# A change to a kernel

A Trainium2 kernel in Tile. Each change is traced through the code before it is run; then its result is given, and at the end why.

## The inputs

From the reference program:

~~~python
kernel_name = 'mk_adj_resnorm_d2_adj_512_7a4ee6'
def setup_inputs(seed: int = 0):
    np.random.seed(seed)
    _w = jnp.asarray
    def _rec_inputs():
        import jax
        import jax.numpy as jnp
        _gk = jax.random.key(seed)
        x = -0.0002928 + 1 * jax.random.normal(jax.random.fold_in(_gk, 1), (128, 128, 512), jnp.float32)
        _a = jax.random.bernoulli(jax.random.fold_in(_gk, 2), 0.125, (128, 128))
        _af = _a.astype(jnp.float32)
        adj = _af
        return x, adj
    x, adj = _rec_inputs()
    def _L0_gnn_setup():
        import jax, jax.numpy as jnp
        import numpy as np
        B, N, D, H = (4, 2048, 512, 8)
        HD = D // H
        key = jax.random.key(seed)
        ks = jax.random.split(key, 10)
        x = jax.random.normal(ks[0], (B, N, D), dtype=jnp.float32)
        adj = (jax.random.uniform(ks[1], (N, N)) < 0.1).astype(jnp.float32)
        s = 1.0 / np.sqrt(D)
        Wq = jax.random.normal(ks[2], (D, D), dtype=jnp.float32) * s
        Wk = jax.random.normal(ks[3], (D, D), dtype=jnp.float32) * s
        Wv = jax.random.normal(ks[4], (D, D), dtype=jnp.float32) * s
        Wo = jax.random.normal(ks[5], (D, D), dtype=jnp.float32) * s
        bq = jnp.zeros((D,), jnp.float32)
        bk = jnp.zeros((D,), jnp.float32)
        bv = jnp.zeros((D,), jnp.float32)
        bo = jnp.zeros((D,), jnp.float32)
        return {'x': x, 'adj': adj, 'Wq': Wq, 'bq': bq, 'Wk': Wk, 'bk': bk, 'Wv': Wv, 'bv': bv, 'Wo': Wo, 'bo': bo}
    _L0_gnn_all = _L0_gnn_setup()
    _L0_gnn_in = {k: v for k, v in _L0_gnn_all.items() if k in ('Wq', 'bq', 'Wk', 'bk', 'Wv', 'bv', 'Wo', 'bo', )}
    del _L0_gnn_all
    def _L1_gnn_setup():
        import jax, jax.numpy as jnp
        import numpy as np
        ALPHA = 0.2
        key = jax.random.key(seed)
        k0, k1, k2, k3 = jax.random.split(key, 4)
        B, N, C, F = (64, 1024, 512, 512)
        x = jax.random.normal(k0, (B, N, C), dtype=jnp.float32)
        W = jax.random.normal(k1, (C, F), dtype=jnp.float32) * (1.414 / np.sqrt(C + F))
        a = jax.random.normal(k2, (2 * F, 1), dtype=jnp.float32) * (1.414 / np.sqrt(2 * F + 1))
        beta = jnp.ones((1,), dtype=jnp.float32)
        mask = (jax.random.uniform(k3, (N, N)) < 0.3).astype(jnp.float32)
        return {'x': x, 'W': W, 'a': a, 'beta': beta, 'mask': mask}
    _L1_gnn_all = _L1_gnn_setup()
    _L1_gnn_in = {k: v for k, v in _L1_gnn_all.items() if k in ('W', 'a', 'beta', )}
    del _L1_gnn_all
    return {
        "x": x,
        "adj": adj,
        "L0_gnn_Wq": _L0_gnn_in["Wq"],
        "L0_gnn_bq": _L0_gnn_in["bq"],
        "L0_gnn_Wk": _L0_gnn_in["Wk"],
        "L0_gnn_bk": _L0_gnn_in["bk"],
        "L0_gnn_Wv": _L0_gnn_in["Wv"],
        "L0_gnn_bv": _L0_gnn_in["bv"],
        "L0_gnn_Wo": _L0_gnn_in["Wo"],
        "L0_gnn_bo": _L0_gnn_in["bo"],
        "L1_gnn_W": _L1_gnn_in["W"],
        "L1_gnn_a": _L1_gnn_in["a"],
        "L1_gnn_beta": _L1_gnn_in["beta"],
    }
~~~

## The kernel

This version passes the check below.

~~~python
from contextlib import ExitStack
import concourse.bass as bass
import concourse.tile as tile
from concourse import mybir
from concourse.masks import make_identity
from concourse._compat import with_exitstack
F32 = mybir.dt.float32
AF = mybir.ActivationFunctionType
ALU = mybir.AluOpType
AX = mybir.AxisListType
P = 128
Q = 32
EPS = 1e-5
ALPHA = 0.2
NEG = 1000000000.0
@with_exitstack
def gnn_two_layers(
    ctx: ExitStack,
    tc: tile.TileContext,
    x: bass.AP,
    adj: bass.AP,
    wq: bass.AP,
    bq: bass.AP,
    wk: bass.AP,
    bk: bass.AP,
    wv: bass.AP,
    bv: bass.AP,
    wo: bass.AP,
    bo: bass.AP,
    w1: bass.AP,
    a1: bass.AP,
    beta: bass.AP,
    out: bass.AP,
):
    nc = tc.nc
    B, N, D = x.shape
    H = 8
    HD = D // H
    NC = D // P
    HP = H // 2
    G = 2
    NG = B // G
    HF = D // 2
    SCALE = 1.0 / HD**0.5
    assert N == P and NC == 2 * G and HP == NC
    cpool = ctx.enter_context(tc.tile_pool(name="const", bufs=1))
    grp = ctx.enter_context(tc.tile_pool(name="grp", bufs=2))
    wk2 = ctx.enter_context(tc.tile_pool(name="wk2", bufs=2))
    st = ctx.enter_context(tc.tile_pool(name="st", bufs=3))
    ps_mm = ctx.enter_context(tc.tile_pool(name="ps_mm", bufs=4, space=bass.MemoryType.PSUM))
    ps_tr = ctx.enter_context(tc.tile_pool(name="ps_tr", bufs=2, space=bass.MemoryType.PSUM))
    ps_sc = ctx.enter_context(tc.tile_pool(name="ps_sc", bufs=1, space=bass.MemoryType.PSUM))
    def load_blocks(g):
        t = grp.tile([P, G, 4, P], F32, tag="xb", name=f"xblk_{g}", bufs=3)
        for a in range(4):
            nc.sync.dma_start(
                out=t[a * Q : (a + 1) * Q].rearrange("r t b d -> r (t b) d"),
                in_=x[g * G : (g + 1) * G, :, a * P : (a + 1) * P].rearrange(
                    "t (b r) d -> r (t b) d", r=Q
                ),
            )
        return t
    def load_x(b):
        t = wk2.tile([P, D], F32, tag="x", name=f"x_{b}", bufs=5)
        nc.sync.dma_start(out=t, in_=x[b])
        return t
    def turned(name):
        return cpool.tile([P, NC, D], F32, tag=name, name=name)
    def load_turned(t, src, cols):
        for a in range(4):
            nc.sync.dma_start(
                out=t[a * Q : (a + 1) * Q, :, cols],
                in_=src[a * P : (a + 1) * P, cols].rearrange("(m c) f -> c m f", c=Q),
            )
    def broadcast(pool, src, n, name):
        t = pool.tile([P, n], F32, tag=name, name=name)
        nc.scalar.dma_start(out=t, in_=src.rearrange("(o n) -> o n", o=1).broadcast_to([P, n]))
        return t
    def column(src, name):
        t = cpool.tile([P, NC], F32, tag=name, name=name)
        nc.scalar.dma_start(out=t, in_=src.rearrange("(c p) -> p c", p=P))
        return t
    wv_sb, wq_sb, wk_sb = turned("wv_sb"), turned("wq_sb"), turned("wk_sb")
    xblk = {0: load_blocks(0)}
    for half in range(2):
        cols = slice(half * HF, (half + 1) * HF)
        load_turned(wq_sb, wq, cols)
        load_turned(wk_sb, wk, cols)
        if half == 0:
            bq_c = column(bq, "bq_c")
            bk_c = column(bk, "bk_c")
    load_turned(wv_sb, wv, slice(0, D))
    adj_sb = cpool.tile([P, N], F32, tag="adj_sb", name="adj_sb")
    nc.scalar.dma_start(out=adj_sb, in_=adj)
    xblk[1] = load_blocks(1)
    xn = {0: load_x(0)}
    bo_b = broadcast(cpool, bo, D, "bo_b")
    bv_c = column(bv, "bv_c")
    beta_b = broadcast(cpool, beta, 1, "beta_b")
    a_b = broadcast(grp, a1.rearrange("f o -> (f o)"), 2 * D, "xb0")
    wo_sb = cpool.tile([P, NC, D], F32, tag="wo_sb", name="wo_sb")
    nc.sync.dma_start(out=wo_sb, in_=wo.rearrange("(c p) f -> p c f", p=P))
    w1_sb = cpool.tile([P, NC, D], F32, tag="w1_sb", name="w1_sb")
    nc.sync.dma_start(out=w1_sb, in_=w1.rearrange("(c p) f -> p c f", p=P))
    ident = cpool.tile([P, P], F32, tag="ident", name="ident")
    make_identity(nc, ident)
    mhalf = cpool.tile([P, 1], F32, tag="mhalf", name="mhalf")
    nc.gpsimd.memset(mhalf, -0.5)
    amask = cpool.tile([P, N], F32, tag="amask", name="amask")
    nc.vector.tensor_scalar(amask, adj_sb, 1.0, NEG, ALU.subtract, ALU.mult)
    beta_i = cpool.tile([P, P], F32, tag="beta_i", name="beta_i")
    nc.vector.tensor_scalar(beta_i, ident, beta_b, None, ALU.mult)
    wa_row = [cpool.tile([P, D], F32, tag=f"wa_row{j}", name=f"wa_row{j}") for j in range(2)]
    wa_col = cpool.tile([P, 2, NC], F32, tag="wa_col", name="wa_col")
    def wa_columns():
        for j in range(2):
            for c in range(NC):
                t = wk2.tile([P, D], F32, tag="u", name=f"wa_t_{j}_{c}")
                nc.vector.scalar_tensor_tensor(
                    t, w1_sb[:, c, :], 1.0, a_b[:, j * D : (j + 1) * D], ALU.mult, ALU.mult,
                    accum_out=wa_col[:, j, c : c + 1],
                )
    def wa_rows():
        for j in range(2):
            pt = ps_tr.tile([P, NC, P], F32, tag="tr", name=f"pwa_{j}")
            for c in range(NC):
                nc.tensor.transpose(
                    pt[:, c, :], wa_col[:, j, c : c + 1].broadcast_to([P, P]), ident
                )
            mean = st.tile([P, 1], F32, tag="wm", name=f"wa_mean_{j}")
            row = wa_row[j]
            nc.vector.tensor_copy(row, pt.rearrange("p c n -> p (c n)"))
            nc.vector.reduce_sum(mean, row, axis=AX.X)
            nc.vector.tensor_scalar(mean, mean, 1.0 / D, None, ALU.mult)
            nc.vector.tensor_scalar(row, row, mean, None, ALU.subtract)
    xT, qT, kT, vb = {}, {}, {}, {}
    def turn_x(g, t):
        if t == 0:
            xT[g] = grp.tile([P, NC, G * N], F32, tag="xT", name=f"xT_{g}")
        nc.vector.transpose(
            xT[g][:, :, t * N : (t + 1) * N].rearrange("p m (b r) -> p b m r", r=Q),
            xblk[g][:, t].rearrange("p b (m c) -> p b m c", c=Q),
        )
    def stage_a_v(b):
        g, i = divmod(b, G)
        pv = ps_mm.tile([P, D], F32, tag="mm", name=f"pv_{b}")
        for c in range(NC):
            nc.tensor.matmul(
                pv, xT[g][:, c, i * N : (i + 1) * N], wv_sb[:, c, :],
                start=(c == 0), stop=(c == NC - 1),
            )
        t = wk2.tile([P, D], F32, tag="v", name=f"v_{b}", bufs=3)
        nc.scalar.copy(t, pv)
        vb[b] = t
    def stage_a_qk(g, i, w_sb, b_c, tiles, name):
        if i == 0:
            tiles[g] = grp.tile([P, NC, G * N], F32, tag=name, name=f"{name}_{g}")
        pq = ps_mm.tile([P, 2, G * N], F32, tag="mm", name=f"p{name}_{g}_{i}")
        for k in range(2):
            m = 2 * i + k
            for c in range(NC):
                nc.tensor.matmul(
                    pq[:, k, :], w_sb[:, c, m * P : (m + 1) * P], xT[g][:, c, :],
                    start=(c == 0), stop=(c == NC - 1),
                )
        dst = tiles[g][:, 2 * i : 2 * i + 2, :]
        bias = b_c[:, 2 * i : 2 * i + 2]
        nc.vector.tensor_tensor(
            dst, pq, bias.rearrange("p (m o) -> p m o", o=1).broadcast_to([P, 2, G * N]), ALU.add
        )
    attn, xr = {}, {}
    def stage_b_scores(b):
        g, i = divmod(b, G)
        psc = ps_sc.tile([P, 2, HP, N], F32, tag="sc", name=f"psc_{b}")
        rows = slice(i * N, (i + 1) * N)
        for m in range(HP):
            for j in range(2):
                feats = slice(j * HD, (j + 1) * HD)
                nc.tensor.matmul(
                    psc[:, j, m, :], qT[g][feats, m, rows], kT[g][feats, m, rows],
                    start=True, stop=True,
                )
        return psc
    def stage_b_softmax(b, psc):
        s = wk2.tile([P, H, N], F32, tag="s", name=f"s_{b}")
        nc.vector.scalar_tensor_tensor(
            s, psc.rearrange("p j m n -> p (j m) n"), SCALE,
            amask.rearrange("p (o n) -> p o n", o=1).broadcast_to([P, H, N]),
            ALU.mult, ALU.add,
        )
        nmax = st.tile([P, H], F32, tag="nmax", name=f"nmax_{b}")
        nc.vector.tensor_reduce(nmax, s, AX.X, ALU.max, negate=True)
        rsum = st.tile([P, H], F32, tag="rsum", name=f"rsum_{b}")
        for h in range(H):
            nc.scalar.activation(
                s[:, h, :], s[:, h, :], AF.Exp, bias=nmax[:, h : h + 1],
                accum_out=rsum[:, h : h + 1],
            )
        rinv = st.tile([P, H], F32, tag="rinv", name=f"rinv_{b}")
        nc.vector.reciprocal(rinv, rsum)
        nc.gpsimd.tensor_tensor(
            s, s, rinv.rearrange("p (h o) -> p h o", o=1).broadcast_to([P, H, N]), ALU.mult
        )
        attn[b] = s
        r = wk2.tile([P, D], F32, tag="xr", name=f"xr_{b}", bufs=2)
        nc.gpsimd.tensor_tensor(r, xn.pop(b), bo_b, ALU.add)
        xr[b] = r
    attnT, oT, x1 = {}, {}, {}
    def stage_c_transpose(b, half):
        if half == 0:
            attnT[b] = wk2.tile([P, H, N], F32, tag="attnT", name=f"attnT_{b}")
        pt = ps_tr.tile([P, HP, N], F32, tag="tr", name=f"pat_{b}_{half}")
        for m in range(HP):
            nc.tensor.transpose(pt[:, m, :], attn[b][:, half * HP + m, :], ident)
        dst = attnT[b][:, half * HP : (half + 1) * HP, :]
        if half == 0:
            nc.scalar.copy(dst, pt)
        else:
            nc.vector.tensor_copy(dst, pt)
            del attn[b]
    def stage_c_av(b):
        po = ps_mm.tile([P, NC, N], F32, tag="mm", name=f"po_{b}")
        for m in range(HP):
            for j in range(2):
                h = 2 * m + j
                nc.tensor.matmul(
                    po[j * HD : (j + 1) * HD, m, :],
                    vb[b][:, h * HD : (h + 1) * HD],
                    attnT[b][:, j * HP + m, :],
                    start=True, stop=True,
                )
        t = wk2.tile([P, NC, N], F32, tag="oT", name=f"oT_{b}")
        nc.vector.tensor_tensor(
            t, po, bv_c.rearrange("p (m o) -> p m o", o=1).broadcast_to([P, NC, N]), ALU.add
        )
        oT[b] = t
        del attnT[b], vb[b]
    def rstd_of(src, name):
        stats = st.tile([P, nc.vector.BN_STATS_DIM], F32, tag="stats", name=f"stats_{name}")
        nc.vector.bn_stats(stats, src)
        mv = st.tile([P, nc.vector.BN_AGGR_DIM], F32, tag="mv", name=f"mv_{name}")
        nc.vector.bn_aggr(mv, stats)
        ve = st.tile([P, 1], F32, tag="ve", name=f"ve_{name}")
        nc.vector.tensor_scalar(ve, mv[:, 1:2], EPS, None, ALU.add)
        rstd = st.tile([P, 1], F32, tag="rstd", name=f"rstd_{name}")
        nc.gpsimd.tensor_tensor(rstd, ve, mhalf, ALU.pow)
        return mv, rstd
    def stage_c_out(b):
        pw = ps_mm.tile([P, D], F32, tag="mm", name=f"pw_{b}")
        for c in range(NC):
            nc.tensor.matmul(
                pw, oT[b][:, c, :], wo_sb[:, c, :], start=(c == 0), stop=(c == NC - 1)
            )
        y = wk2.tile([P, D], F32, tag="y", name=f"y_{b}")
        nc.vector.tensor_tensor(y, pw, xr[b], ALU.add)
        mv, rstd = rstd_of(y, f"c{b}")
        s12 = st.tile([P, 2], F32, tag="s12", name=f"s12_{b}")
        for j in (1, 0):
            z = wk2.tile([P, D], F32, tag="u", name=f"ya_{b}_{j}")
            nc.vector.scalar_tensor_tensor(
                z, y, 1.0, wa_row[j], ALU.mult, ALU.mult, accum_out=s12[:, j : j + 1]
            )
        nc.vector.tensor_scalar(s12, s12, rstd, None, ALU.mult)
        att[b] = s12
        t = wk2.tile([P, D], F32, tag="x1", name=f"x1_{b}", bufs=4)
        nc.vector.tensor_scalar(t, y, mv[:, 0:1], rstd, ALU.subtract, ALU.mult)
        x1[b] = t
        del oT[b], xr[b]
    att, zT = {}, {}
    def stage_d_softmax(b):
        s12 = att.pop(b)
        s1 = s12[:, 0:1]
        pb = ps_tr.tile([P, N], F32, tag="tr", name=f"pb_{b}")
        nc.tensor.transpose(pb, s12[:, 1:2].broadcast_to([P, P]), ident)
        v = wk2.tile([P, N], F32, tag="ev", name=f"ev_{b}")
        nc.vector.scalar_tensor_tensor(v, pb, s1, adj_sb, ALU.add, ALU.mult)
        e = wk2.tile([P, N], F32, tag="ee", name=f"ee_{b}")
        nc.vector.scalar_tensor_tensor(e, v, ALPHA, v, ALU.mult, ALU.max)
        nmax = st.tile([P, 1], F32, tag="emax", name=f"emax_{b}")
        nc.vector.tensor_reduce(nmax, e, AX.X, ALU.max, negate=True)
        rsum = st.tile([P, 1], F32, tag="esum", name=f"esum_{b}")
        nc.scalar.activation(e, e, AF.Exp, bias=nmax, accum_out=rsum)
        rinv = st.tile([P, 1], F32, tag="einv", name=f"einv_{b}")
        nc.vector.reciprocal(rinv, rsum)
        t = wk2.tile([P, N], F32, tag="att", name=f"att_{b}")
        nc.vector.scalar_tensor_tensor(t, e, rinv, beta_i, ALU.mult, ALU.add)
        att[b] = t
    def stage_f_transpose(b):
        pt = ps_tr.tile([P, N], F32, tag="tr", name=f"pat1_{b}")
        nc.tensor.transpose(pt, att.pop(b), ident)
        t = wk2.tile([P, N], F32, tag="attT1", name=f"attT1_{b}")
        nc.vector.tensor_copy(t, pt)
        att[b] = t
    def stage_f_aggregate(b):
        pz = ps_mm.tile([P, NC, N], F32, tag="mm", name=f"pz_{b}")
        t = att.pop(b)
        for c in range(NC):
            nc.tensor.matmul(
                pz[:, c, :], x1[b][:, c * P : (c + 1) * P], t, start=True, stop=True
            )
        zT[b] = wk2.tile([P, NC, N], F32, tag="zT", name=f"zT_{b}")
        nc.scalar.copy(zT[b], pz)
    def stage_f_out(b):
        py = ps_mm.tile([P, D], F32, tag="mm", name=f"py_{b}")
        z = zT.pop(b)
        for c in range(NC):
            nc.tensor.matmul(
                py, z[:, c, :], w1_sb[:, c, :], start=(c == 0), stop=(c == NC - 1)
            )
        ex = wk2.tile([P, D], F32, tag="ex", name=f"ex_{b}")
        nc.scalar.activation(ex, py, AF.Exp)
        u = wk2.tile([P, D], F32, tag="u", name=f"u_{b}")
        nc.vector.scalar_tensor_tensor(u, py, 0.0, x1.pop(b), ALU.max, ALU.add)
        nc.vector.scalar_tensor_tensor(u, ex, 1.0, u, ALU.min, ALU.add)
        mv, rstd = rstd_of(u, f"f{b}")
        nmr = st.tile([P, 1], F32, tag="nmr", name=f"nmr_{b}")
        nc.vector.scalar_tensor_tensor(nmr, mv[:, 0:1], -1.0, rstd, ALU.mult, ALU.mult)
        o = wk2.tile([P, D], F32, tag="o", name=f"o_{b}")
        nc.scalar.activation(o, u, AF.Identity, bias=nmr, scale=rstd)
        nc.sync.dma_start(out=out[b], in_=o)
    def step(b):
        g, i = divmod(b + 1, G)
        a, s = g < NG, 0 <= b < B
        c, d = 0 <= b - 1 < B, 0 <= b - 2 < B
        if i == 0 and g + 2 < NG:
            xblk[g + 2] = load_blocks(g + 2)
        if b >= 0 and b + 1 < B:
            xn[b + 1] = load_x(b + 1)
        if a:
            stage_a_qk(g, i, wq_sb, bq_c, qT, "qT")
        if d:
            stage_d_softmax(b - 2)
        if c:
            stage_c_transpose(b - 1, 0)
        if a:
            stage_a_qk(g, i, wk_sb, bk_c, kT, "kT")
        if g + 1 < NG:
            turn_x(g + 1, i)
        if c:
            stage_c_transpose(b - 1, 1)
        if d:
            stage_f_transpose(b - 2)
        if c:
            stage_c_av(b - 1)
        if s:
            psc = stage_b_scores(b)
        if d:
            stage_f_aggregate(b - 2)
        if s:
            stage_b_softmax(b, psc)
            stage_a_v(b)
        if b == 0:
            wa_columns()
        if b == 1:
            wa_rows()
        if c:
            stage_c_out(b - 1)
        if d:
            stage_f_out(b - 2)
    with tc.manual_schedule(engines={mybir.EngineType.PE}):
        for t in range(G):
            turn_x(0, t)
        for b in range(-1, B + 2):
            step(b)
_INS = [
    "x", "adj", "L0_gnn_Wq", "L0_gnn_bq", "L0_gnn_Wk", "L0_gnn_bk", "L0_gnn_Wv", "L0_gnn_bv",
    "L0_gnn_Wo", "L0_gnn_bo", "L1_gnn_W", "L1_gnn_a", "L1_gnn_beta",
]
_OUTS = [((128, 128, 512), "float32")]
def kernel(**inputs):
    import numpy as _np
    import concourse.bacc as _bacc
    import concourse.tile as _tile
    from concourse import mybir as _mybir
    from concourse.bass_utils import run_bass_kernel_spmd as _run
    nc = _bacc.Bacc("TRN2", target_bir_lowering=False, num_devices=1)
    arrays, args = {}, []
    for name in _INS:
        a = _np.ascontiguousarray(inputs[name])
        arrays[f"in_{name}_dram"] = a
        args.append(nc.dram_tensor(f"in_{name}_dram", a.shape, _mybir.dt.from_np(a.dtype), kind="ExternalInput").ap())
    for i, (shape, dtype) in enumerate(_OUTS):
        dt = _mybir.dt.from_np(_np.dtype(dtype))
        args.append(nc.dram_tensor(f"out_{i}_dram", shape, dt, kind="ExternalOutput").ap())
    with _tile.TileContext(nc) as tc:
        gnn_two_layers(tc, *args)
    r = _run(nc, [arrays], core_ids=[0])
    got = tuple(r.results[0][f"out_{i}_dram"] for i in range(len(_OUTS)))
    return got[0]
~~~

## The check

Each version is built for the chip and then run in the instruction-level simulator with its race detector on. The run must end, and the outputs must be finite and agree with the reference within bounds. A version can fail by a data race, a semaphore race, a deadlock, NaN or inf, wrong values, a read of memory that it has not written, or a refusal by the build. The simulator fills memory that was never written with NaN and refuses most reads of bytes that still belong to an earlier tile. Tile gives a tile its slot at its first write; tiles of one tag take their slots in the order in which the code first writes them, while other ready work may be reordered; a deadlock over slots is found when the kernel is built.

## Change 1, to the kernel above

~~~diff
--- before.py
+++ after.py
@@ -13,6 +13,7 @@
 EPS = 1e-5
 ALPHA = 0.2
 NEG = 1000000000.0
+STEP = 41.0
 @with_exitstack
 def gnn_two_layers(
     ctx: ExitStack,
@@ -48,10 +49,10 @@
     wk2 = ctx.enter_context(tc.tile_pool(name="wk2", bufs=2))
     st = ctx.enter_context(tc.tile_pool(name="st", bufs=3))
     ps_mm = ctx.enter_context(tc.tile_pool(name="ps_mm", bufs=4, space=bass.MemoryType.PSUM))
-    ps_tr = ctx.enter_context(tc.tile_pool(name="ps_tr", bufs=2, space=bass.MemoryType.PSUM))
-    ps_sc = ctx.enter_context(tc.tile_pool(name="ps_sc", bufs=1, space=bass.MemoryType.PSUM))
+    ps_sc = ctx.enter_context(tc.tile_pool(name="ps_sc", bufs=2, space=bass.MemoryType.PSUM))
+    scr = ctx.enter_context(tc.tile_pool(name="scr", bufs=4, space=bass.MemoryType.DRAM))
     def load_blocks(g):
-        t = grp.tile([P, G, 4, P], F32, tag="xb", name=f"xblk_{g}", bufs=3)
+        t = grp.tile([P, G, 4, P], F32, tag="xb", name=f"xblk_{g}", bufs=2)
         for a in range(4):
             nc.sync.dma_start(
                 out=t[a * Q : (a + 1) * Q].rearrange("r t b d -> r (t b) d"),
@@ -61,7 +62,7 @@
             )
         return t
     def load_x(b):
-        t = wk2.tile([P, D], F32, tag="x", name=f"x_{b}", bufs=5)
+        t = wk2.tile([P, D], F32, tag="x", name=f"x_{b}", bufs=4)
         nc.sync.dma_start(out=t, in_=x[b])
         return t
     def turned(name):
@@ -93,7 +94,7 @@
     adj_sb = cpool.tile([P, N], F32, tag="adj_sb", name="adj_sb")
     nc.scalar.dma_start(out=adj_sb, in_=adj)
     xblk[1] = load_blocks(1)
-    xn = {0: load_x(0)}
+    xn = {b: load_x(b) for b in range(G)}
     bo_b = broadcast(cpool, bo, D, "bo_b")
     bv_c = column(bv, "bv_c")
     beta_b = broadcast(cpool, beta, 1, "beta_b")
@@ -104,7 +105,7 @@
     nc.sync.dma_start(out=w1_sb, in_=w1.rearrange("(c p) f -> p c f", p=P))
     ident = cpool.tile([P, P], F32, tag="ident", name="ident")
     make_identity(nc, ident)
-    mhalf = cpool.tile([P, 1], F32, tag="mhalf", name="mhalf")
+    mhalf = cpool.tile([P, G], F32, tag="mhalf", name="mhalf")
     nc.gpsimd.memset(mhalf, -0.5)
     amask = cpool.tile([P, N], F32, tag="amask", name="amask")
     nc.vector.tensor_scalar(amask, adj_sb, 1.0, NEG, ALU.subtract, ALU.mult)
@@ -122,7 +123,7 @@
                 )
     def wa_rows():
         for j in range(2):
-            pt = ps_tr.tile([P, NC, P], F32, tag="tr", name=f"pwa_{j}")
+            pt = ps_mm.tile([P, NC, P], F32, tag="mm", name=f"pwa_{j}")
             for c in range(NC):
                 nc.tensor.transpose(
                     pt[:, c, :], wa_col[:, j, c : c + 1].broadcast_to([P, P]), ident
@@ -133,7 +134,7 @@
             nc.vector.reduce_sum(mean, row, axis=AX.X)
             nc.vector.tensor_scalar(mean, mean, 1.0 / D, None, ALU.mult)
             nc.vector.tensor_scalar(row, row, mean, None, ALU.subtract)
-    xT, qT, kT, vb = {}, {}, {}, {}
+    xT, qT, kT, pqk, vb, pv = {}, {}, {}, {}, {}, {}
     def turn_x(g, t):
         if t == 0:
             xT[g] = grp.tile([P, NC, G * N], F32, tag="xT", name=f"xT_{g}")
@@ -141,227 +142,299 @@
             xT[g][:, :, t * N : (t + 1) * N].rearrange("p m (b r) -> p b m r", r=Q),
             xblk[g][:, t].rearrange("p b (m c) -> p b m c", c=Q),
         )
-    def stage_a_v(b):
-        g, i = divmod(b, G)
-        pv = ps_mm.tile([P, D], F32, tag="mm", name=f"pv_{b}")
+    def qk_chunk(g, m, w_sb, name):
+        if m % 2 == 0:
+            pqk[name, m // 2] = ps_mm.tile([P, 2, G * N], F32, tag="mm", name=f"p{name}_{g}_{m}")
         for c in range(NC):
             nc.tensor.matmul(
-                pv, xT[g][:, c, i * N : (i + 1) * N], wv_sb[:, c, :],
+                pqk[name, m // 2][:, m % 2, :], w_sb[:, c, m * P : (m + 1) * P], xT[g][:, c, :],
                 start=(c == 0), stop=(c == NC - 1),
             )
-        t = wk2.tile([P, D], F32, tag="v", name=f"v_{b}", bufs=3)
-        nc.scalar.copy(t, pv)
-        vb[b] = t
-    def stage_a_qk(g, i, w_sb, b_c, tiles, name):
-        if i == 0:
+    def qk_evict(g, m, tiles, b_c, name):
+        if m == 0:
             tiles[g] = grp.tile([P, NC, G * N], F32, tag=name, name=f"{name}_{g}")
-        pq = ps_mm.tile([P, 2, G * N], F32, tag="mm", name=f"p{name}_{g}_{i}")
-        for k in range(2):
-            m = 2 * i + k
-            for c in range(NC):
-                nc.tensor.matmul(
-                    pq[:, k, :], w_sb[:, c, m * P : (m + 1) * P], xT[g][:, c, :],
-                    start=(c == 0), stop=(c == NC - 1),
-                )
-        dst = tiles[g][:, 2 * i : 2 * i + 2, :]
-        bias = b_c[:, 2 * i : 2 * i + 2]
+        bias = b_c[:, m : m + 2].rearrange("p (m o) -> p m o", o=1)
         nc.vector.tensor_tensor(
-            dst, pq, bias.rearrange("p (m o) -> p m o", o=1).broadcast_to([P, 2, G * N]), ALU.add
-        )
-    attn, xr = {}, {}
-    def stage_b_scores(b):
-        g, i = divmod(b, G)
-        psc = ps_sc.tile([P, 2, HP, N], F32, tag="sc", name=f"psc_{b}")
+            tiles[g][:, m : m + 2, :], pqk[name, m // 2], bias.broadcast_to([P, 2, G * N]), ALU.add
+        )
+    def v_product(b):
+        g, i = divmod(b, G)
+        pv[b] = ps_mm.tile([P, D], F32, tag="mm", name=f"pv_{b}")
+        for c in range(NC):
+            nc.tensor.matmul(
+                pv[b], xT[g][:, c, i * N : (i + 1) * N], wv_sb[:, c, :],
+                start=(c == 0), stop=(c == NC - 1),
+            )
+    def v_evict(b):
+        vb[b] = wk2.tile([P, D], F32, tag="v", name=f"v_{b}", bufs=4)
+        nc.scalar.copy(vb[b], pv.pop(b))
+    psc, s_t, nmax, rsum, rinv, sb, scr_t, ab, xr = {}, {}, {}, {}, {}, {}, {}, {}, {}
+    def scores(b):
+        g, i = divmod(b, G)
+        psc[b] = ps_sc.tile([P, 2, HP, N], F32, tag="sc", name=f"psc_{b}")
         rows = slice(i * N, (i + 1) * N)
         for m in range(HP):
             for j in range(2):
                 feats = slice(j * HD, (j + 1) * HD)
                 nc.tensor.matmul(
-                    psc[:, j, m, :], qT[g][feats, m, rows], kT[g][feats, m, rows],
+                    psc[b][:, j, m, :], qT[g][feats, m, rows], kT[g][feats, m, rows],
                     start=True, stop=True,
                 )
-        return psc
-    def stage_b_softmax(b, psc):
-        s = wk2.tile([P, H, N], F32, tag="s", name=f"s_{b}")
+    def mask(b):
+        s_t[b] = wk2.tile([P, H, N], F32, tag="s", name=f"s_{b}")
         nc.vector.scalar_tensor_tensor(
-            s, psc.rearrange("p j m n -> p (j m) n"), SCALE,
+            s_t[b], psc.pop(b).rearrange("p j m n -> p (j m) n"), SCALE,
             amask.rearrange("p (o n) -> p o n", o=1).broadcast_to([P, H, N]),
             ALU.mult, ALU.add,
         )
-        nmax = st.tile([P, H], F32, tag="nmax", name=f"nmax_{b}")
-        nc.vector.tensor_reduce(nmax, s, AX.X, ALU.max, negate=True)
-        rsum = st.tile([P, H], F32, tag="rsum", name=f"rsum_{b}")
+    def row_max(b):
+        nmax[b] = st.tile([P, H], F32, tag="nmax", name=f"nmax_{b}")
+        nc.vector.tensor_reduce(nmax[b], s_t[b], AX.X, ALU.max, negate=True)
+    def exps(b):
+        rsum[b] = st.tile([P, H], F32, tag="rsum", name=f"rsum_{b}")
         for h in range(H):
             nc.scalar.activation(
-                s[:, h, :], s[:, h, :], AF.Exp, bias=nmax[:, h : h + 1],
-                accum_out=rsum[:, h : h + 1],
-            )
-        rinv = st.tile([P, H], F32, tag="rinv", name=f"rinv_{b}")
-        nc.vector.reciprocal(rinv, rsum)
-        nc.gpsimd.tensor_tensor(
-            s, s, rinv.rearrange("p (h o) -> p h o", o=1).broadcast_to([P, H, N]), ALU.mult
-        )
-        attn[b] = s
-        r = wk2.tile([P, D], F32, tag="xr", name=f"xr_{b}", bufs=2)
-        nc.gpsimd.tensor_tensor(r, xn.pop(b), bo_b, ALU.add)
-        xr[b] = r
-    attnT, oT, x1 = {}, {}, {}
-    def stage_c_transpose(b, half):
+                s_t[b][:, h, :], s_t[b][:, h, :], AF.Exp, bias=nmax[b][:, h : h + 1],
+                accum_out=rsum[b][:, h : h + 1],
+            )
+    def row_inv(b):
+        rinv[b] = st.tile([P, H], F32, tag="rinv", name=f"rinv_{b}")
+        nc.vector.reciprocal(rinv[b], rsum.pop(b))
+    def normalise(b):
+        sb[b] = wk2.tile([P, 4, H, Q], F32, tag="sb", name=f"sb_{b}")
+        s = s_t.pop(b)
+        for h in range(H):
+            nc.scalar.mul(
+                sb[b][:, :, h, :], s[:, h, :].rearrange("p (b c) -> p b c", c=Q),
+                rinv[b][:, h : h + 1],
+            )
+    def attn_write(b):
+        scr_t[b] = scr.tile([P, 4, H * Q], F32, tag="scr", name=f"scr_{b}")
+        nc.sync.dma_start(out=scr_t[b], in_=sb.pop(b).rearrange("p b h c -> p b (h c)"))
+    def attn_read(b):
+        ab[b] = wk2.tile([P, 4, H * Q], F32, tag="ab", name=f"ab_{b}")
+        for n in range(4):
+            nc.sync.dma_start(
+                out=ab[b][n * Q : (n + 1) * Q],
+                in_=scr_t[b][:, n, :].rearrange("(a r) e -> r a e", r=Q),
+            )
+    def residual(b):
+        xr[b] = wk2.tile([P, D], F32, tag="xr", name=f"xr_{b}", bufs=4)
+        nc.gpsimd.tensor_tensor(xr[b], xn.pop(b), bo_b, ALU.add)
+    attnT, po, oT, pw, y, x1, stats, mv, ve, rstd, s12 = ({} for _ in range(11))
+    def turn_attn(b, half):
         if half == 0:
             attnT[b] = wk2.tile([P, H, N], F32, tag="attnT", name=f"attnT_{b}")
-        pt = ps_tr.tile([P, HP, N], F32, tag="tr", name=f"pat_{b}_{half}")
-        for m in range(HP):
-            nc.tensor.transpose(pt[:, m, :], attn[b][:, half * HP + m, :], ident)
-        dst = attnT[b][:, half * HP : (half + 1) * HP, :]
-        if half == 0:
-            nc.scalar.copy(dst, pt)
-        else:
-            nc.vector.tensor_copy(dst, pt)
-            del attn[b]
-    def stage_c_av(b):
-        po = ps_mm.tile([P, NC, N], F32, tag="mm", name=f"po_{b}")
+        rows = slice(2 * half, 2 * half + 2)
+        nc.vector.transpose(
+            attnT[b].rearrange("p h (a r) -> p a h r", r=Q)[:, rows],
+            ab[b].rearrange("p a (h c) -> p a h c", c=Q)[:, rows],
+        )
+    def attend(b):
+        po[b] = ps_mm.tile([P, NC, N], F32, tag="mm", name=f"po_{b}")
         for m in range(HP):
             for j in range(2):
                 h = 2 * m + j
                 nc.tensor.matmul(
-                    po[j * HD : (j + 1) * HD, m, :],
+                    po[b][j * HD : (j + 1) * HD, m, :],
                     vb[b][:, h * HD : (h + 1) * HD],
                     attnT[b][:, j * HP + m, :],
                     start=True, stop=True,
                 )
-        t = wk2.tile([P, NC, N], F32, tag="oT", name=f"oT_{b}")
+    def attend_evict(b):
+        oT[b] = wk2.tile([P, NC, N], F32, tag="oT", name=f"oT_{b}")
         nc.vector.tensor_tensor(
-            t, po, bv_c.rearrange("p (m o) -> p m o", o=1).broadcast_to([P, NC, N]), ALU.add
-        )
-        oT[b] = t
-        del attnT[b], vb[b]
-    def rstd_of(src, name):
-        stats = st.tile([P, nc.vector.BN_STATS_DIM], F32, tag="stats", name=f"stats_{name}")
-        nc.vector.bn_stats(stats, src)
-        mv = st.tile([P, nc.vector.BN_AGGR_DIM], F32, tag="mv", name=f"mv_{name}")
-        nc.vector.bn_aggr(mv, stats)
-        ve = st.tile([P, 1], F32, tag="ve", name=f"ve_{name}")
-        nc.vector.tensor_scalar(ve, mv[:, 1:2], EPS, None, ALU.add)
-        rstd = st.tile([P, 1], F32, tag="rstd", name=f"rstd_{name}")
-        nc.gpsimd.tensor_tensor(rstd, ve, mhalf, ALU.pow)
-        return mv, rstd
-    def stage_c_out(b):
-        pw = ps_mm.tile([P, D], F32, tag="mm", name=f"pw_{b}")
+            oT[b], po.pop(b),
+            bv_c.rearrange("p (m o) -> p m o", o=1).broadcast_to([P, NC, N]), ALU.add,
+        )
+    def project(b):
+        pw[b] = ps_mm.tile([P, D], F32, tag="mm", name=f"pw_{b}")
         for c in range(NC):
             nc.tensor.matmul(
-                pw, oT[b][:, c, :], wo_sb[:, c, :], start=(c == 0), stop=(c == NC - 1)
-            )
-        y = wk2.tile([P, D], F32, tag="y", name=f"y_{b}")
-        nc.vector.tensor_tensor(y, pw, xr[b], ALU.add)
-        mv, rstd = rstd_of(y, f"c{b}")
-        s12 = st.tile([P, 2], F32, tag="s12", name=f"s12_{b}")
-        for j in (1, 0):
-            z = wk2.tile([P, D], F32, tag="u", name=f"ya_{b}_{j}")
-            nc.vector.scalar_tensor_tensor(
-                z, y, 1.0, wa_row[j], ALU.mult, ALU.mult, accum_out=s12[:, j : j + 1]
-            )
-        nc.vector.tensor_scalar(s12, s12, rstd, None, ALU.mult)
-        att[b] = s12
-        t = wk2.tile([P, D], F32, tag="x1", name=f"x1_{b}", bufs=4)
-        nc.vector.tensor_scalar(t, y, mv[:, 0:1], rstd, ALU.subtract, ALU.mult)
-        x1[b] = t
-        del oT[b], xr[b]
-    att, zT = {}, {}
-    def stage_d_softmax(b):
-        s12 = att.pop(b)
-        s1 = s12[:, 0:1]
-        pb = ps_tr.tile([P, N], F32, tag="tr", name=f"pb_{b}")
-        nc.tensor.transpose(pb, s12[:, 1:2].broadcast_to([P, P]), ident)
-        v = wk2.tile([P, N], F32, tag="ev", name=f"ev_{b}")
-        nc.vector.scalar_tensor_tensor(v, pb, s1, adj_sb, ALU.add, ALU.mult)
-        e = wk2.tile([P, N], F32, tag="ee", name=f"ee_{b}")
-        nc.vector.scalar_tensor_tensor(e, v, ALPHA, v, ALU.mult, ALU.max)
-        nmax = st.tile([P, 1], F32, tag="emax", name=f"emax_{b}")
-        nc.vector.tensor_reduce(nmax, e, AX.X, ALU.max, negate=True)
-        rsum = st.tile([P, 1], F32, tag="esum", name=f"esum_{b}")
-        nc.scalar.activation(e, e, AF.Exp, bias=nmax, accum_out=rsum)
-        rinv = st.tile([P, 1], F32, tag="einv", name=f"einv_{b}")
-        nc.vector.reciprocal(rinv, rsum)
-        t = wk2.tile([P, N], F32, tag="att", name=f"att_{b}")
-        nc.vector.scalar_tensor_tensor(t, e, rinv, beta_i, ALU.mult, ALU.add)
-        att[b] = t
-    def stage_f_transpose(b):
-        pt = ps_tr.tile([P, N], F32, tag="tr", name=f"pat1_{b}")
-        nc.tensor.transpose(pt, att.pop(b), ident)
-        t = wk2.tile([P, N], F32, tag="attT1", name=f"attT1_{b}")
-        nc.vector.tensor_copy(t, pt)
-        att[b] = t
-    def stage_f_aggregate(b):
-        pz = ps_mm.tile([P, NC, N], F32, tag="mm", name=f"pz_{b}")
-        t = att.pop(b)
+                pw[b], oT[b][:, c, :], wo_sb[:, c, :], start=(c == 0), stop=(c == NC - 1)
+            )
+    def residual_sum(b):
+        y[b] = wk2.tile([P, D], F32, tag="y", name=f"y_{b}")
+        nc.vector.tensor_tensor(y[b], pw.pop(b), xr.pop(b), ALU.add)
+    def bn_stats(src, b, name):
+        stats[b] = st.tile([P, nc.vector.BN_STATS_DIM], F32, tag="stats", name=f"stats_{name}_{b}")
+        nc.vector.bn_stats(stats[b], src[b])
+    def bn_aggr(b, name):
+        g, i = divmod(b, G)
+        if i == 0:
+            mv[name, g] = st.tile(
+                [P, G, nc.vector.BN_AGGR_DIM], F32, tag=f"mv{name}", name=f"mv_{name}_{g}"
+            )
+        nc.vector.bn_aggr(mv[name, g][:, i, :], stats.pop(b))
+    def add_eps(g, name):
+        ve[name, g] = st.tile([P, G], F32, tag=f"ve{name}", name=f"ve_{name}_{g}")
+        nc.vector.tensor_scalar(ve[name, g], mv[name, g][:, :, 1], EPS, None, ALU.add)
+    def inv_std(g, name):
+        rstd[name, g] = st.tile([P, G], F32, tag=f"rstd{name}", name=f"rstd_{name}_{g}")
+        nc.gpsimd.tensor_tensor(rstd[name, g], ve.pop((name, g)), mhalf, ALU.pow)
+    def row_product(b, j):
+        g, i = divmod(b, G)
+        if i == 0 and j == 0:
+            s12[g] = st.tile([P, G, 2], F32, tag="s12", name=f"s12_{g}")
+        z = wk2.tile([P, D], F32, tag="u", name=f"ya_{b}_{j}")
+        nc.vector.scalar_tensor_tensor(
+            z, y[b], 1.0, wa_row[j], ALU.mult, ALU.mult, accum_out=s12[g][:, i, j : j + 1]
+        )
+    def scale_s(g):
+        s = st.tile([P, G, 2], F32, tag="s12n", name=f"s12n_{g}")
+        r = rstd["c", g].rearrange("p (i o) -> p i o", o=1).broadcast_to([P, G, 2])
+        nc.vector.tensor_tensor(s, s12[g], r, ALU.mult)
+        s12[g] = s
+    def norm_c(b):
+        g, i = divmod(b, G)
+        x1[b] = wk2.tile([P, D], F32, tag="x1", name=f"x1_{b}", bufs=4)
+        nc.vector.tensor_scalar(
+            x1[b], y.pop(b), mv["c", g][:, i, 0:1], rstd["c", g][:, i : i + 1],
+            ALU.subtract, ALU.mult,
+        )
+    pb, ev, ee, emax, esum, einv, att, pat, attT = ({} for _ in range(9))
+    def spread_s2(g):
+        pb[g] = ps_mm.tile([P, G, N], F32, tag="mm", name=f"pb_{g}")
+        for i in range(G):
+            nc.tensor.transpose(pb[g][:, i, :], s12[g][:, i, 1:2].broadcast_to([P, P]), ident)
+    def edge(g, i):
+        if i == 0:
+            ev[g] = wk2.tile([P, G, N], F32, tag="ev", name=f"ev_{g}")
+        nc.vector.scalar_tensor_tensor(
+            ev[g][:, i, :], pb[g][:, i, :], s12[g][:, i, 0:1], adj_sb, ALU.add, ALU.mult
+        )
+    def leaky(g):
+        ee[g] = wk2.tile([P, G, N], F32, tag="ee", name=f"ee_{g}")
+        nc.vector.scalar_tensor_tensor(ee[g], ev[g], ALPHA, ev[g], ALU.mult, ALU.max)
+    def edge_max(g):
+        emax[g] = st.tile([P, G], F32, tag="emax", name=f"emax_{g}")
+        nc.vector.tensor_reduce(emax[g], ee[g], AX.X, ALU.max, negate=True)
+    def edge_exp(g):
+        esum[g] = st.tile([P, G], F32, tag="esum", name=f"esum_{g}")
+        for i in range(G):
+            nc.scalar.activation(
+                ee[g][:, i, :], ee[g][:, i, :], AF.Exp, bias=emax[g][:, i : i + 1],
+                accum_out=esum[g][:, i : i + 1],
+            )
+    def edge_inv(g):
+        einv[g] = st.tile([P, G], F32, tag="einv", name=f"einv_{g}")
+        nc.vector.reciprocal(einv[g], esum.pop(g))
+    def weights(g, i):
+        if i == 0:
+            att[g] = wk2.tile([P, G, N], F32, tag="att", name=f"att_{g}")
+        nc.vector.scalar_tensor_tensor(
+            att[g][:, i, :], ee[g][:, i, :], einv[g][:, i : i + 1], beta_i, ALU.mult, ALU.add
+        )
+    def turn_weights(g):
+        pat[g] = ps_mm.tile([P, G, N], F32, tag="mm", name=f"pat_{g}")
+        for i in range(G):
+            nc.tensor.transpose(pat[g][:, i, :], att[g][:, i, :], ident)
+    def weights_evict(g):
+        attT[g] = wk2.tile([P, G, N], F32, tag="attT", name=f"attT_{g}")
+        nc.vector.tensor_copy(attT[g], pat.pop(g))
+    pz, zT, py, ex, u, nmr, o_t = ({} for _ in range(7))
+    def aggregate(b):
+        g, i = divmod(b, G)
+        pz[b] = ps_mm.tile([P, NC, N], F32, tag="mm", name=f"pz_{b}")
         for c in range(NC):
             nc.tensor.matmul(
-                pz[:, c, :], x1[b][:, c * P : (c + 1) * P], t, start=True, stop=True
-            )
+                pz[b][:, c, :], x1[b][:, c * P : (c + 1) * P], attT[g][:, i, :],
+                start=True, stop=True,
+            )
+    def aggregate_evict(b):
         zT[b] = wk2.tile([P, NC, N], F32, tag="zT", name=f"zT_{b}")
-        nc.scalar.copy(zT[b], pz)
-    def stage_f_out(b):
-        py = ps_mm.tile([P, D], F32, tag="mm", name=f"py_{b}")
-        z = zT.pop(b)
+        nc.scalar.copy(zT[b], pz.pop(b))
+    def transform(b):
+        py[b] = ps_mm.tile([P, D], F32, tag="mm", name=f"py_{b}")
         for c in range(NC):
             nc.tensor.matmul(
-                py, z[:, c, :], w1_sb[:, c, :], start=(c == 0), stop=(c == NC - 1)
-            )
-        ex = wk2.tile([P, D], F32, tag="ex", name=f"ex_{b}")
-        nc.scalar.activation(ex, py, AF.Exp)
-        u = wk2.tile([P, D], F32, tag="u", name=f"u_{b}")
-        nc.vector.scalar_tensor_tensor(u, py, 0.0, x1.pop(b), ALU.max, ALU.add)
-        nc.vector.scalar_tensor_tensor(u, ex, 1.0, u, ALU.min, ALU.add)
-        mv, rstd = rstd_of(u, f"f{b}")
-        nmr = st.tile([P, 1], F32, tag="nmr", name=f"nmr_{b}")
-        nc.vector.scalar_tensor_tensor(nmr, mv[:, 0:1], -1.0, rstd, ALU.mult, ALU.mult)
-        o = wk2.tile([P, D], F32, tag="o", name=f"o_{b}")
-        nc.scalar.activation(o, u, AF.Identity, bias=nmr, scale=rstd)
-        nc.sync.dma_start(out=out[b], in_=o)
-    def step(b):
-        g, i = divmod(b + 1, G)
-        a, s = g < NG, 0 <= b < B
-        c, d = 0 <= b - 1 < B, 0 <= b - 2 < B
-        if i == 0 and g + 2 < NG:
-            xblk[g + 2] = load_blocks(g + 2)
-        if b >= 0 and b + 1 < B:
-            xn[b + 1] = load_x(b + 1)
-        if a:
-            stage_a_qk(g, i, wq_sb, bq_c, qT, "qT")
-        if d:
-            stage_d_softmax(b - 2)
-        if c:
-            stage_c_transpose(b - 1, 0)
-        if a:
-            stage_a_qk(g, i, wk_sb, bk_c, kT, "kT")
-        if g + 1 < NG:
-            turn_x(g + 1, i)
-        if c:
-            stage_c_transpose(b - 1, 1)
-        if d:
-            stage_f_transpose(b - 2)
-        if c:
-            stage_c_av(b - 1)
-        if s:
-            psc = stage_b_scores(b)
-        if d:
-            stage_f_aggregate(b - 2)
-        if s:
-            stage_b_softmax(b, psc)
-            stage_a_v(b)
-        if b == 0:
-            wa_columns()
-        if b == 1:
-            wa_rows()
-        if c:
-            stage_c_out(b - 1)
-        if d:
-            stage_f_out(b - 2)
-    with tc.manual_schedule(engines={mybir.EngineType.PE}):
-        for t in range(G):
-            turn_x(0, t)
-        for b in range(-1, B + 2):
-            step(b)
+                py[b], zT[b][:, c, :], w1_sb[:, c, :], start=(c == 0), stop=(c == NC - 1)
+            )
+    def elu_exp(b):
+        ex[b] = wk2.tile([P, D], F32, tag="ex", name=f"ex_{b}")
+        nc.scalar.activation(ex[b], py[b], AF.Exp)
+    def elu_max(b):
+        u[b] = wk2.tile([P, D], F32, tag="uf", name=f"u_{b}", bufs=3)
+        nc.vector.scalar_tensor_tensor(u[b], py.pop(b), 0.0, x1.pop(b), ALU.max, ALU.add)
+    def elu_sum(b):
+        nc.vector.scalar_tensor_tensor(u[b], ex.pop(b), 1.0, u[b], ALU.min, ALU.add)
+    def shift(g):
+        nmr[g] = st.tile([P, G], F32, tag="nmr", name=f"nmr_{g}")
+        nc.vector.scalar_tensor_tensor(
+            nmr[g], mv["f", g][:, :, 0], -1.0, rstd["f", g], ALU.mult, ALU.mult
+        )
+    def norm_f(b):
+        g, i = divmod(b, G)
+        o_t[b] = wk2.tile([P, D], F32, tag="o", name=f"o_{b}")
+        nc.scalar.activation(
+            o_t[b], u.pop(b), AF.Identity,
+            bias=nmr[g][:, i : i + 1], scale=rstd["f", g][:, i : i + 1],
+        )
+    def store(b):
+        nc.sync.dma_start(out=out[b], in_=o_t.pop(b))
+    def fetch_blocks(g):
+        if g not in xblk:
+            xblk[g] = load_blocks(g)
+    def fetch_x(b):
+        if b not in xn:
+            xn[b] = load_x(b)
+    pieces = []
+    def at(place, fn, *args):
+        pieces.append((place, len(pieces), fn, args))
+    def lay(g):
+        t0 = g * STEP
+        b0, b1 = g * G, g * G + 1
+        def put(*rows):
+            for place, fn, *args in rows:
+                at(t0 + place, fn, *args)
+        put(
+            (-52.0, fetch_blocks, g), (-14.0, fetch_x, b0), (-13.0, fetch_x, b1),
+            (19.7, attn_write, b0), (22.2, attn_write, b1),
+            (22.7, attn_read, b0), (25.2, attn_read, b1),
+            (87.5, store, b0), (88.0, store, b1),
+            (-23.1, qk_chunk, g, 0, wq_sb, "qT"), (-21.4, qk_chunk, g, 1, wq_sb, "qT"),
+            (-19.7, qk_chunk, g, 2, wq_sb, "qT"), (-17.7, qk_chunk, g, 3, wq_sb, "qT"),
+            (-16.0, qk_chunk, g, 0, wk_sb, "kT"), (-14.2, qk_chunk, g, 1, wk_sb, "kT"),
+            (-12.3, qk_chunk, g, 2, wk_sb, "kT"), (-8.7, qk_chunk, g, 3, wk_sb, "kT"),
+            (2.0, scores, b0), (2.9, scores, b1), (4.0, v_product, b0), (7.5, v_product, b1),
+            (41.0, attend, b0), (41.9, attend, b1), (52.0, project, b0), (55.4, project, b1),
+            (64.2, spread_s2, g), (69.6, turn_weights, g),
+            (71.5, aggregate, b0), (72.4, aggregate, b1),
+            (75.2, transform, b0), (78.6, transform, b1),
+            (-32.0, turn_x, g, 0), (-31.3, turn_x, g, 1),
+            (-18.3, qk_evict, g, 0, qT, bq_c, "qT"), (-15.9, qk_evict, g, 2, qT, bq_c, "qT"),
+            (-11.6, qk_evict, g, 0, kT, bk_c, "kT"), (-6.7, qk_evict, g, 2, kT, bk_c, "kT"),
+            (4.2, mask, b0), (5.4, row_max, b0), (6.6, mask, b1), (7.9, row_max, b1),
+            (11.3, row_inv, b0), (17.7, row_inv, b1),
+            (30.1, turn_attn, b0, 0), (30.8, turn_attn, b0, 1),
+            (31.5, turn_attn, b1, 0), (32.2, turn_attn, b1, 1),
+            (43.6, attend_evict, b0), (44.3, attend_evict, b1),
+            (55.7, residual_sum, b0), (56.4, bn_stats, y, b0, "c"), (57.1, row_product, b0, 0),
+            (57.8, row_product, b0, 1), (58.5, bn_aggr, b0, "c"),
+            (59.1, residual_sum, b1), (59.8, bn_stats, y, b1, "c"), (60.5, bn_aggr, b1, "c"),
+            (60.7, add_eps, g, "c"), (60.9, row_product, b1, 0), (61.5, row_product, b1, 1),
+            (62.2, scale_s, g), (62.4, norm_c, b0), (63.0, norm_c, b1),
+            (64.5, edge, g, 0), (64.8, edge, g, 1), (65.2, leaky, g), (65.6, edge_max, g),
+            (67.4, edge_inv, g), (67.5, weights, g, 0), (67.8, weights, g, 1),
+            (69.9, weights_evict, g),
+            (78.7, elu_max, b0), (79.4, elu_sum, b0), (80.1, bn_stats, u, b0, "f"),
+            (80.8, bn_aggr, b0, "f"),
+            (82.1, elu_max, b1), (82.8, elu_sum, b1), (83.5, bn_stats, u, b1, "f"),
+            (84.2, bn_aggr, b1, "f"), (84.3, add_eps, g, "f"), (86.0, shift, g),
+            (6.9, exps, b0), (11.4, v_evict, b0), (12.0, exps, b1), (16.7, v_evict, b1),
+            (17.3, normalise, b0), (19.6, normalise, b1), (66.0, edge_exp, g),
+            (72.5, aggregate_evict, b0), (73.4, aggregate_evict, b1),
+            (78.6, elu_exp, b0), (82.0, elu_exp, b1), (86.2, norm_f, b0), (87.0, norm_f, b1),
+            (3.6, residual, b0), (4.9, residual, b1),
+            (60.8, inv_std, g, "c"), (84.5, inv_std, g, "f"),
+        )
+    for g in range(NG):
+        lay(g)
+    at(STEP - 6.0, wa_columns)
+    at(STEP + 10.9, wa_rows)
+    with tc.manual_schedule():
+        for _, _, fn, args in sorted(pieces, key=lambda p: p[:2]):
+            fn(*args)
 _INS = [
     "x", "adj", "L0_gnn_Wq", "L0_gnn_bq", "L0_gnn_Wk", "L0_gnn_bk", "L0_gnn_Wv", "L0_gnn_bv",
     "L0_gnn_Wo", "L0_gnn_bo", "L1_gnn_W", "L1_gnn_a", "L1_gnn_beta",
~~~

### Trace

1. Hunks in order.
- `STEP = 41.0` is new.
- Pools: `ps_tr` goes, `ps_sc` gets 2 bufs, and a DRAM pool `scr` with 4 bufs appears. `xb` goes 3 to 2, `x` goes 5 to 4.
- `xn` preloads two items. `mhalf` becomes [P, G]. `wa_rows` takes tag `mm`.
- Stages are split into small functions passing tiles through dicts. The layer 1 attention transpose goes through DRAM (`attn_write`, `attn_read`) and `nc.vector.transpose`.
- Statistics and layer 2 attention are handled per group of two.
- `lay(g)` gives each piece a place, and all pieces run sorted under `tc.manual_schedule()`.

2. PSUM space. `mm` tiles are at most 2 KiB: 4 banks. `sc` is 2*4*128*4 = 4096 B, two banks, times 2 bufs: 4 banks. The total is 8 of 8, so it fits.

3. SBUF space.
- const: five 8 KiB weights, `wa_row` 4, `bo_b` 2, four 0.5 KiB tiles, about 48 KiB.
- grp: `xb` 8, `xT` 8, `qT` 8, `kT` 8, `xb0` 8, giving 40.
- wk2: x 8, u 4, v 8, s 8, sb 8, ab 8, xr 8, attnT 8, oT 4, y 4, x1 8, ev/ee/att/attT 8, zT 4, ex 4, uf 6, o 4, giving 102.

With small `st` tiles the sum is near 192 KiB, against about 208 usable.

4. Do the four `mm` slots ever run out in program order? Spans modulo 41, first write to last read:
- po 0-2.6 and 0.9-3.3; pv 4-11.4 and 7.5-16.7
- pw 11-14.7 and 14.4-18.1; q 17.9-22.7 and 21.3-25.1
- pb 23.2-23.8; k 25-29.4 and 28.7-34.3; pat 28.6-28.9
- pz 30.5-31.5 and 31.4-32.4; py 34.2-37.7 and 37.6-41.1

At most three are live. The one-off is `wa_rows` at 51.9, where pv_2 (from 45) and pv_3 (from 48.5) are live. With `pwa_0` and `pwa_1` that makes four. `project` of b=0 at 52.0 then needs a slot, and `pwa_0` has been read by the copy inside `wa_rows`. Even under strict rotation the wait would be on `v_evict(2)` on ScalarE, which needs nothing from that projection. No cycle.

5. `sc`: scores at 2.0 and 2.9, masks at 4.2 and 6.6, next scores at 43. Two slots suffice, and `mask` precedes reuse.

6. SBUF slots.
- `xb`: group 2 loads at 30; `turn_x(0, 1)` was at -31.3. Group 3 loads at 71, after group 1 turned at 9.7.
- `x`: items 2, 3 at 27, 28; residuals of 0, 1 at 3.6, 4.9.
- `xT`: -32 to 7.5, with the second next group at 50.
- `xr`: written 3.6 and 4.9, read 55.7 and 59.1; the next pair comes at 44.6 and 45.9, so four live in four slots. The fifth comes at 85.6.
- `v`: read by 41.9, next pair 52.4. `y` 55.7-63.0 and `x1` 62.4-82.1 both repeat 41 later, which fits.
- `uf` holds two of three. `s`, `sb`, `ab`, `attnT`, `oT`, `zT` and `o` each hold at most two, all read before the next group's write.
- `st`: `stats` is popped by each `bn_aggr` before the third is needed; `mvc` lasts 58.5-63.0 and `mvf` 80.8-86.0.

Every wait points backwards in one total order, so in-order queues cannot form a cycle.

7. Does each read follow its write under the same name?
- `pqk["qT", 0]` is created at -23.1, finished at -21.4 and evicted at -18.3; `["qT", 1]` runs -19.7, -17.7, -15.9; the kT halves -16.0, -14.2, -11.6 and -12.3, -8.7, -6.7.
- Each 4-matmul chunk ends before the next chunk's `start` clears bits in that bank, so completed sums survive.
- `exps(b0)` 6.9 follows `row_max` 5.4; `row_inv` 11.3 follows. For b1: 7.9, 12.0, 17.7, 19.6.
- `s12[g]` is made at 57.1 with i=0, j=0. All four columns are filled by 61.5, and `scale_s` is at 62.2 after `inv_std` 60.8.
- `add_eps` 60.7 follows both aggregations (58.5, 60.5). For f: 80.8, 84.2, 84.3, 84.5, 86.0.
- `wa_columns` at 35 and `wa_rows` at 51.9 precede the first `row_product` at 57.1.
- The tie at 78.6, `transform(b1)` and `elu_exp(b0)`, touches different tiles.
- Last group, g=63: `store` at 88.0 past t0 closes it. Nothing is left in the list.

8. The DRAM route. `normalise` writes sb[q, n, h, c] = s[q, h, 32n+c] * rinv. `attn_write` covers all 1024 elements per row. `attn_read` puts scr[32a+r, n, h*32+c] at ab[32n+r, a, h*32+c]. Could the block transpose leave a block misplaced? The block in partitions 32n.., at (a, h), swaps r and c: attnT[32n+c, h, 32a+r] = s[32a+r, h, 32n+c]. That is key by query, as `attend` needs. Both halves (a = 0,1 and 2,3) are turned at 30.1 and 30.8, before 41.0. SBUF-side partitions lie in dim 0 only, so the DMA rule holds.

9. Is the DRAM read ordered after the write? The Trainium skill's DMA page says the same queue orders nothing for data; a completion semaphore must. `scr_t[b]` is a pool tile, written and read through the tile itself, so its dependency receives a tracked wait.

10. Operand legality. `nc.scalar.mul` takes a [P, 1] operand; the ScalarE page allows a per-partition pointer for scale, though the builder's check is not printed. GpSimd sees only SBUF operands: xn/bo_b and ve/mhalf, both [P, G]. `edge` and `elu_max` each have one PSUM tensor. `turn_attn` uses 4-D operands with 32-wide inner runs, the form `turn_x` has.

11. Values. `edge` adds s1 to the spread s2 and masks with `adj_sb`. `edge_max` reduces [P, G, N] to [P, G]. `weights` uses its own item's `einv`. ELU without its -1 is a constant shift, removed by the final normalisation.

12. Weighing: no slot cycle, no unwritten read and no index fault was found. The riskiest new access is `attn_read` from DRAM, closed by `in_=scr_t[b][:, n, :]` reading the very tile `attn_write` fills. Residual doubt lies in the builder's treatment of that DRAM tile and of the pointer in `nc.scalar.mul`. The forecast is a pass.

Verdict before the run: it passes the check (chance of passing: 85 in 100).

### Result

The version passed the check. It also gave the right result on a Trainium2 chip.

## Why change 1 passed

A near version read memory that it had not written, or went out of bounds:

~~~text
RuntimeError: Attempt to read data for psum tensor pqT_0_2_158 (id: 2) accessed memory that's partially uninitialized
~~~

From that version to this one:

~~~diff
--- before.py
+++ after.py
@@ -145,8 +145,8 @@
     def qk_chunk(g, m, w_sb, name):
         if m % 2 == 0:
-            pqk[name] = ps_mm.tile([P, 2, G * N], F32, tag="mm", name=f"p{name}_{g}_{m}")
+            pqk[name, m // 2] = ps_mm.tile([P, 2, G * N], F32, tag="mm", name=f"p{name}_{g}_{m}")
         for c in range(NC):
             nc.tensor.matmul(
-                pqk[name][:, m % 2, :], w_sb[:, c, m * P : (m + 1) * P], xT[g][:, c, :],
+                pqk[name, m // 2][:, m % 2, :], w_sb[:, c, m * P : (m + 1) * P], xT[g][:, c, :],
                 start=(c == 0), stop=(c == NC - 1),
             )
@@ -156,5 +156,5 @@
         bias = b_c[:, m : m + 2].rearrange("p (m o) -> p m o", o=1)
         nc.vector.tensor_tensor(
-            tiles[g][:, m : m + 2, :], pqk[name], bias.broadcast_to([P, 2, G * N]), ALU.add
+            tiles[g][:, m : m + 2, :], pqk[name, m // 2], bias.broadcast_to([P, 2, G * N]), ALU.add
         )
     def v_product(b):
~~~

The easiest place to break was the gap between the query chunks and their evictions. In `lay`, `qk_chunk` for `"qT"` runs chunk 0 at -23.1, chunk 1 at -21.4 and chunk 2 at -19.7. `qk_evict` for 0 comes only at -18.3, and chunk 3 at -17.7. So the second PSUM tile exists before the first is read.

The line `pqk[name, m // 2] = ps_mm.tile(...)` keeps both handles, and the eviction at -18.3 reads the tile of chunks 0 and 1, both halves written. The key rows repeat at -12.3 against -11.6 for `"kT"`.

The near version stored `pqk[name]`. Chunk 2 replaced the handle, so the eviction at -18.3 would read `pqT_0_2`, with half 0 written and half 1 not yet written. The message names `pqT_0_2_158` as "partially uninitialized", which fits. It does not name the reader, likely the `tensor_tensor` in `qk_evict`.

The deciding rule comes from the code: a Python dict key holds one handle, and program order decides which. That the simulator refuses the unwritten half is shown by the message. The key omits `g`, which is safe: the next group's chunk 0 comes at 17.9, after the last eviction at -6.7.

The trace in hindsight. The forecast was right. Step 7 decided it: it listed "-19.7, -17.7, -15.9" for `["qT", 1]` beside the -18.3 eviction of `["qT", 0]`, which closes the near version's fault, though it did not remark that the key omits `g`.



Step 9 rested on tracking of the DRAM pool tile and step 10 on an unprinted builder check of the pointer in `nc.scalar.mul`. The pass settles both for the build and simulator, and the correct chip result supports the values there.

To carry over. When a kernel is split into pieces sorted by place and tiles pass through dicts, list for each key every store and read in sorted order, and check that no second store falls between a store and its read.
